# A change to a kernel

A Trainium2 kernel in Tile. Each change is traced through the code before it is run; then its result is given, and at the end why.

## The inputs

From the reference program:

~~~python
kernel_name = 'mk_prb_d1_jaxref_r8_73d949'
_drawn_inputs = setup_inputs
def setup_inputs(seed: int=0):
    np.random.seed(seed)
    _w = jnp.asarray
    def _L0_attn_setup():
        import jax, jax.numpy as jnp
        import numpy as np
        from math import sqrt
        ROPE_BASE = 6000.0
        def _rope_tables(seq_len, rope_dim, dtype):
            inv_freq = 1.0 / ROPE_BASE ** (jnp.arange(0, rope_dim, 2, dtype=jnp.float32) / rope_dim)
            t = jnp.arange(seq_len, dtype=jnp.float32)
            freqs = jnp.outer(t, inv_freq)
            emb = jnp.concatenate([freqs, freqs], axis=-1)
            return (jnp.cos(emb).astype(dtype), jnp.sin(emb).astype(dtype))
        def _rotate_half(x):
            x1, x2 = jnp.split(x, 2, axis=-1)
            return jnp.concatenate([-x2, x1], axis=-1)
        key = jax.random.key(seed)
        k1, k2, k3 = jax.random.split(key, 3)
        B, S, D = (2, 256, 128)
        H, DK = (16, 64)
        x = jax.random.normal(k1, (B, S, D), dtype=jnp.float32)
        W_qkv = jax.random.normal(k2, (3, H, DK, D), dtype=jnp.float32) * 0.02
        W_o = jax.random.normal(k3, (D, H * DK), dtype=jnp.float32) * 0.02
        return {'x': x, 'W_qkv': W_qkv, 'W_o': W_o}
    _L0_attn_in = _L0_attn_setup()
    def _L0_ffn_setup():
        import jax, jax.numpy as jnp
        import numpy as np
        TOP_K = 2
        key = jax.random.key(seed)
        ks = jax.random.split(key, 5)
        B, T, D, F, E = (2, 256, 128, 512, 8)
        x = jax.random.normal(ks[0], (B, T, D), dtype=jnp.float32)
        router_w = jax.random.normal(ks[1], (D, E + 1), dtype=jnp.float32) * 0.02
        router_b = jax.random.normal(ks[2], (E + 1,), dtype=jnp.float32) * 0.02
        w1 = jax.random.normal(ks[3], (E, D, F), dtype=jnp.float32) * 0.02
        w2 = jax.random.normal(ks[4], (E, F, D), dtype=jnp.float32) * 0.02
        return {'x': x, 'router_w': router_w, 'router_b': router_b, 'w1': w1, 'w2': w2}
    _L0_ffn_in = _L0_ffn_setup()
    _d = {'L0_attn_x': _L0_attn_in['x'], 'L0_attn_W_qkv': _L0_attn_in['W_qkv'], 'L0_attn_W_o': _L0_attn_in['W_o'], 'L0_ffn_router_w': _L0_ffn_in['router_w'], 'L0_ffn_router_b': _L0_ffn_in['router_b'], 'L0_ffn_w1': _L0_ffn_in['w1'], 'L0_ffn_w2': _L0_ffn_in['w2']}
    _x0 = _d['L0_attn_x']
    _d['L0_attn_x'] = jax.random.normal(jax.random.fold_in(jax.random.key(seed), 1), (32, 256, 128), dtype=_x0.dtype)
    del _x0
    return _d
def setup_inputs(seed=0):
    import zlib
    import numpy as np
    out = dict(_drawn_inputs(seed))
    spreads = {}
    factors = {'L0_ffn_router_b': 4.64,
     'L0_ffn_w1': 5.693,
     'L0_ffn_w2': 5.602,
     'L0_attn_W_qkv': 2.808,
     'L0_attn_W_o': 2.831}
    for name, (base, spread) in spreads.items():
        noise = np.random.default_rng([zlib.crc32(name.encode()), seed]).standard_normal(out[name].shape)
        drawn = base * np.exp(spread * noise) if base else spread * noise
        out[name] = jnp.asarray(drawn.astype(out[name].dtype))
    for name, factor in factors.items():
        out[name] = (out[name] * factor).astype(out[name].dtype)
    return out
~~~

## The kernel

This version passes the check below.

~~~python
import math
from contextlib import ExitStack
import numpy as np
import concourse.bass as bass
import concourse.tile as tile
from concourse import mybir
from concourse.masks import make_identity
from concourse._compat import with_exitstack
F32 = mybir.dt.float32
F32R = mybir.dt.float32r
BF16 = mybir.dt.bfloat16
I32 = mybir.dt.int32
U32 = mybir.dt.uint32
AF = mybir.ActivationFunctionType
ALU = mybir.AluOpType
AX = mybir.AxisListType
PSUM = bass.MemoryType.PSUM
DRAM = bass.MemoryType.DRAM
P = 128
SEQ = 256
D = 128
H = 16
DK = 64
FF = 512
E = 8
E1 = 9
GT = 512
BLK = 512
BIG = 1.0e30
ROPE_BASE = 6000.0
def n_blocks(ntok):
    return 2 * ntok // BLK + E
@with_exitstack
def tile_attention_moe(
    ctx: ExitStack,
    tc: tile.TileContext,
    x: bass.AP,
    wqk: bass.AP,
    wv: bass.AP,
    wo: bass.AP,
    rw: bass.AP,
    rb: bass.AP,
    w1: bass.AP,
    w2: bass.AP,
    rope: bass.AP,
    mask: bass.AP,
    tri: bass.AP,
    iota: bass.AP,
    out: bass.AP,
):
    nc = tc.nc
    NB_, S_, D_ = x.shape
    NTOK = NB_ * S_
    NT = NTOK // P
    NG = NTOK // GT
    NBLK = n_blocks(NTOK)
    NSLOT = NBLK * BLK
    NJ = NTOK // BLK
    xf = x.rearrange("b s d -> (b s) d")
    of = out.rearrange("b s d -> (b s) d")
    def grp(ap, g):
        return ap[g * GT : (g + 1) * GT, :].rearrange("(n p) d -> p n d", p=P)
    dram = ctx.enter_context(tc.tile_pool(name="dram", bufs=1, space=DRAM))
    dr3 = ctx.enter_context(tc.tile_pool(name="dr3", bufs=3, space=DRAM))
    cp = ctx.enter_context(tc.tile_pool(name="cp", bufs=1))
    p1 = ctx.enter_context(tc.tile_pool(name="p1", bufs=1))
    p2 = ctx.enter_context(tc.tile_pool(name="p2", bufs=2))
    p3 = ctx.enter_context(tc.tile_pool(name="p3", bufs=3))
    p4 = ctx.enter_context(tc.tile_pool(name="p4", bufs=4))
    p6 = ctx.enter_context(tc.tile_pool(name="p6", bufs=6))
    psA = ctx.enter_context(tc.tile_pool(name="psA", bufs=2, space=PSUM))
    psS = ctx.enter_context(tc.tile_pool(name="psS", bufs=2, space=PSUM))
    psT = ctx.enter_context(tc.tile_pool(name="psT", bufs=2, space=PSUM))
    psO = ctx.enter_context(tc.tile_pool(name="psO", bufs=1, space=PSUM))
    psY = ctx.enter_context(tc.tile_pool(name="psY", bufs=1, space=PSUM))
    xnd = dram.tile([NTOK, D], F32, name="xnd")
    xnt = dram.tile([NG, P, 2, GT], F32, name="xnt")
    accd = dram.tile([NTOK, D], F32, name="accd")
    xg = dram.tile([NSLOT + NTOK, D], F32, name="xg")
    wsc = dram.tile([E * P, 4 * FF], F32, name="wsc")
    eps = cp.tile([P, 1], F32, name="eps")
    nc.vector.memset(eps, 1e-5)
    warm = cp.tile([P, 1], F32, name="warm")
    nc.scalar.activation(warm, eps, AF.Sqrt)
    ident = cp.tile([P, P], F32, name="ident")
    make_identity(nc, ident)
    rope_sb = cp.tile([P, 2, SEQ], F32, name="rope_sb")
    mask_sb = cp.tile([P, 384], F32, name="mask_sb")
    cosb = rope_sb[:, 0:1, :].to_broadcast([P, 2, SEQ])
    sinb = rope_sb[:, 1:2, :].to_broadcast([P, 2, SEQ])
    def split(hi, lo, src):
        nc.scalar.copy(hi, src)
        nc.vector.tensor_tensor(out=lo, in0=src, in1=hi.bitcast(F32), op=ALU.subtract)
    def mm3(ps, ah, al, bh, bl, first=True, last=True):
        nc.tensor.matmul(ps, ah, bh, start=first, stop=False)
        nc.tensor.matmul(ps, ah, bl, start=False, stop=False)
        nc.tensor.matmul(ps, al, bh, start=False, stop=last)
    NQK = 2 * 2 * 4 * P
    wqk_h = cp.tile([P, NQK], F32R, name="wqk_h")
    wqk_l = cp.tile([P, NQK], F32R, name="wqk_l")
    wv_h = cp.tile([P, H * DK], F32R, name="wv_h")
    wv_l = cp.tile([P, H * DK], F32R, name="wv_l")
    wo_h = cp.tile([P, 8, P], F32R, name="wo_h")
    wo_l = cp.tile([P, 8, P], F32R, name="wo_l")
    rw_h = cp.tile([P, 16], F32R, name="rw_h")
    rw_l = cp.tile([P, 16], F32R, name="rw_l")
    def load_split(hi, lo, src):
        n = src.shape[1]
        t = p2.tile([P, 1024], F32, tag="wt", name="wtmp")
        nc.sync.dma_start(t[:, :n], src)
        for c in range(0, n, 512):
            d = slice(c, min(n, c + 512))
            split(hi[:, d], lo[:, d], t[:, d])
    def wqk_half(hq):
        c = slice(hq * 1024, (hq + 1) * 1024)
        load_split(wqk_h[:, c], wqk_l[:, c], wqk[:, c])
    rwt = cp.tile([P, 16], F32, name="rwt")
    rbb = cp.tile([P, E1], F32, name="rbb")
    def weights_rest():
        nc.vector.memset(rwt, 0.0)
        nc.sync.dma_start(rwt[:, :E1], rw)
        split(rw_h, rw_l, rwt)
        nc.sync.dma_start(rbb, rb.partition_broadcast(P))
        load_split(wo_h.rearrange("p a b -> p (a b)"), wo_l.rearrange("p a b -> p (a b)"), wo)
    tri_sb = cp.tile([P, P], BF16, name="tri_sb")
    ones_sb = cp.tile([P, P], BF16, name="ones_sb")
    NIO = iota.shape[1]
    iota_sb = cp.tile([P, NIO], F32, name="iota_sb")
    def route_constants():
        trit = p2.tile([P, P], F32, tag="trit", name="trit", bufs=1)
        nc.sync.dma_start(trit, tri)
        nc.vector.tensor_copy(tri_sb, trit)
        nc.vector.memset(ones_sb, 1.0)
        nc.sync.dma_start(iota_sb, iota)
    io_e = iota_sb[:, 0:E1]
    io_blk = iota_sb[:, 16 : 16 + NBLK]
    io_thr = iota_sb[:, 16 + NBLK : 16 + NBLK + NJ]
    io_p = iota_sb[:, NIO - 1 : NIO]
    io_tri = iota_sb[:, NIO - 65 : NIO - 1]
    rstd = cp.tile([P, NT], F32, name="rstd")
    mv = cp.tile([P, NT, 2], F32, name="mv")
    def moments(g):
        xt = p3.tile([P, 4, D], F32, tag="xt", name="xt")
        nc.sync.dma_start(xt, grp(xf, g))
        for i in range(4):
            bs = p4.tile([P, 6], F32, tag="bs", name="bs")
            nc.vector.bn_stats(out=bs, in_=xt[:, i, :])
            nc.vector.bn_aggr(out=mv[:, g * 4 + i, :], in_=bs)
        return xt
    def spread(g0, g1):
        sl = slice(g0 * 4, g1 * 4)
        nc.scalar.activation(rstd[:, sl], mv[:, sl, 1], AF.Sqrt, bias=eps)
        nc.vector.reciprocal(rstd[:, sl], rstd[:, sl])
    lg = cp.tile([P, NT, E1], F32, name="lg")
    later = {}
    now = [0]
    def after(n, f):
        later.setdefault(now[0] + n, []).append(f)
    def run_later():
        for f in later.pop(now[0], []):
            f()
    def flush_later():
        while later:
            now[0] += 1
            run_later()
    def norm(g, xt=None):
        if xt is None:
            xt = p3.tile([P, 4, D], F32, tag="xt", name="xt")
            nc.sync.dma_start(xt, grp(xf, g))
        xn = p2.tile([P, 4, D], F32, tag="xn", name="xn")
        for i in range(4):
            t = g * 4 + i
            nc.vector.tensor_scalar(
                out=xn[:, i, :], in0=xt[:, i, :], scalar1=mv[:, t, 0:1], scalar2=rstd[:, t : t + 1],
                op0=ALU.subtract, op1=ALU.mult,
            )
        nc.sync.dma_start(grp(xnd, g), xn)
        return xn
    def turn_x(g, xn):
        ps = psA.tile([P, GT], F32, tag="psA", name="ps_xt")
        for i in range(4):
            nc.tensor.transpose(ps[:, i * P : (i + 1) * P], xn[:, i, :], ident)
        hl = p2.tile([P, 2, GT], F32R, tag="xhl", name="xhl")
        split(hl[:, 0, :], hl[:, 1, :], ps)
        nc.sync.dma_start(xnt[g], hl.bitcast(F32))
        return hl
    def logits(g, hl):
        pl = psA.tile([P, 4, 128], F32, tag="psA", name="ps_lg")
        for i in range(4):
            mm3(pl[:, i, 0:16], hl[:, 0, i * P : (i + 1) * P], hl[:, 1, i * P : (i + 1) * P], rw_h, rw_l)
        nc.vector.tensor_tensor(
            out=lg[:, g * 4 : g * 4 + 4, :], in0=pl[:, :, 0:E1],
            in1=rbb.unsqueeze(1).to_broadcast([P, 4, E1]), op=ALU.add,
        )
    def proj_steps(g, hq, ready=None):
        st = {}
        def load():
            hl = ready
            if hl is None:
                hl = p2.tile([P, 2, GT], F32R, tag="xhl2", name="xhl2")
                nc.sync.dma_start(hl.bitcast(F32), xnt[g])
            st["hl"] = hl
            st["dq"] = dr3.tile([8, DK, 2, GT], F32, tag="dq", name="dq")
            st["r1"] = p2.tile([P, 2, GT], F32, tag="r1", name="r1")
            st["r2"] = p2.tile([P, 2, GT], F32, tag="r2", name="r2")
            st["n"] = p1.tile([P, 2, 2, GT], F32, tag="nn", name="nn")
            st["qk"] = []
            st["v"] = p2.tile([P, 4, 8 * DK], F32, tag="v", name="v")
        def wcols(q, k):
            c = ((hq * 2 + q) * 4 + k) * P
            return wqk_h[:, c : c + P], wqk_l[:, c : c + P]
        def rot(q, k):
            hl = st["hl"]
            wh, wl = wcols(q, k)
            ps = psA.tile([P, 2, SEQ], F32, tag="psA", name="ps_x")
            mm3(ps, wh, wl, hl[:, 0, :], hl[:, 1, :])
            a = p2.tile([P, 2, SEQ], F32, tag=f"ma{k}", name="ma", bufs=1)
            b = p2.tile([P, 2, SEQ], F32, tag=f"mb{k}", name="mb", bufs=1)
            nc.vector.tensor_tensor(out=a, in0=ps, in1=cosb, op=ALU.mult)
            nc.vector.tensor_tensor(out=b, in0=ps, in1=sinb, op=ALU.mult)
            st["x", k] = (a, b)
            if k == 0:
                return
            (x1c, x1s), (x2c, x2s) = st["x", 0], st["x", 1]
            v = lambda t: t[:, q, :].rearrange("p (a b) -> p a b", a=2)
            nc.gpsimd.tensor_tensor(out=v(st["r1"]), in0=x1c, in1=x2s, op=ALU.subtract)
            nc.gpsimd.tensor_tensor(out=v(st["r2"]), in0=x2c, in1=x1s, op=ALU.add)
            if q == 1:
                dv = st["dq"].rearrange("h r a b -> h r (a b)")
                f = lambda t: t.rearrange("p a b -> p (a b)")
                nc.sync.dma_start(dv[:, 0:16, :], f(st["r1"]))
                nc.sync.dma_start(dv[:, 16:32, :], f(st["r2"]))
        def keep(k):
            hl = st["hl"]
            for q in range(2):
                wh, wl = wcols(q, 2 + k)
                ps = psA.tile([P, GT], F32, tag="psA", name="ps_n")
                mm3(ps, wh, wl, hl[:, 0, :], hl[:, 1, :])
                nc.scalar.copy(st["n"][:, k, q, :], ps)
            dv = st["dq"].rearrange("h r a b -> h r (a b)")
            nc.sync.dma_start(dv[4 * k : 4 * k + 4, 32:64, :], st["n"][:, k].rearrange("p a b -> p (a b)"))
            src = st["dq"].rearrange("(j w) r a b -> (w r) j a b", w=2)
            for j in (2 * k, 2 * k + 1):
                qk = p6.tile([P, 2, GT], F32, tag="qk", name="qk")
                nc.sync.dma_start(qk, src[:, j])
                st["qk"].append(qk)
        def val(i):
            hl = st["hl"]
            ps = psA.tile([P, 8 * DK], F32, tag="psA", name="ps_v")
            c = slice(hq * 8 * DK, (hq + 1) * 8 * DK)
            t = slice(i * P, (i + 1) * P)
            mm3(ps, hl[:, 0, t], hl[:, 1, t], wv_h[:, c], wv_l[:, c])
            nc.scalar.copy(st["v"][:, i, :], ps)
        steps = [
            lambda: (load(), rot(0, 0)), lambda: rot(0, 1), lambda: (rot(1, 0), val(0)), lambda: (rot(1, 1), val(1)),
            lambda: keep(0), lambda: keep(1), lambda: val(2), lambda: val(3),
        ]
        return st, steps
    ysum = {}
    class Step:
        pass
    def scores(p):
        qk, t0 = p.st["qk"][p.j], p.b * SEQ
        s = [psS.tile([P, 384], F32, tag="psS", name="ps_s") for _ in range(2)]
        for c in range(2):
            for w in range(2):
                r = slice(w * DK, (w + 1) * DK)
                o = s[w][:, 0:P] if c == 0 else s[w][:, P:384]
                nc.tensor.matmul(
                    o, qk[r, 0, t0 + c * P : t0 + (c + 1) * P], qk[r, 1, t0 : t0 + (c + 1) * P],
                    start=True, stop=True,
                )
        nm = p4.tile([P, 4], F32, tag="nm", name="nm")
        p.sm = p4.tile([P, 4], F32, tag="sm", name="sm")
        p.pr = []
        for w in range(2):
            e = p6.tile([P, 384], F32, tag="pr", name="pr")
            p.pr.append(e)
            for c in range(2):
                q = slice(0, P) if c == 0 else slice(P, 384)
                k = slice(2 * w + c, 2 * w + c + 1)
                nc.vector.tensor_tensor_reduce(
                    out=s[w][:, q], in0=s[w][:, q], in1=mask_sb[:, q], scale=-0.125, scalar=3.0e38,
                    op0=ALU.add, op1=ALU.min, accum_out=nm[:, k],
                )
                nc.scalar.activation(e[:, q], s[w][:, q], AF.Exp, bias=nm[:, k], scale=-1.0, accum_out=p.sm[:, k])
    def flip(p):
        rs = p4.tile([P, 4], F32, tag="rs", name="rs")
        nc.vector.reciprocal(rs, p.sm)
        p.et = []
        for w in range(2):
            e = p.pr[w]
            for c in range(2):
                q = slice(0, P) if c == 0 else slice(P, 384)
                nc.vector.tensor_scalar(
                    out=e[:, q], in0=e[:, q], scalar1=rs[:, 2 * w + c : 2 * w + c + 1], scalar2=None, op0=ALU.mult
                )
            pt = psT.tile([P, 384], F32, tag="psT", name="ps_t")
            for c in range(3):
                nc.tensor.transpose(pt[:, c * P : (c + 1) * P], e[:, c * P : (c + 1) * P], ident)
            et = p4.tile([P, 384], F32, tag="et", name="et")
            nc.scalar.copy(et, pt)
            p.et.append(et)
    def mix_in(p):
        st, j, b, t0 = p.st, p.j, p.b, p.b * SEQ
        if b == 0:
            st["o"] = psO.tile([P, GT], F32, tag="psO", name="ps_o")
        po, v = st["o"], st["v"]
        for w in range(2):
            et = p.et[w]
            oo = po[w * DK : (w + 1) * DK, t0 : t0 + SEQ]
            hc = (2 * j + w) * DK
            nc.tensor.matmul(oo, v[:, 2 * b, hc : hc + DK], et[:, 0:SEQ], start=True, stop=False)
            nc.tensor.matmul(oo[:, P:], v[:, 2 * b + 1, hc : hc + DK], et[:, SEQ:], start=False, stop=True)
        if b == 1:
            oh = p2.tile([P, GT], F32R, tag="oh", name="oh")
            ol = p2.tile([P, GT], F32R, tag="ol", name="ol")
            split(oh, ol, po)
            after(1, lambda: project(p.g, p.hq * 4 + j, oh, ol))
    def project(g, c, oh, ol):
        if c == 0:
            ysum[g] = psY.tile([P, GT], F32, tag="psY", name="ps_y")
        mm3(ysum[g], wo_h[:, c, :], wo_l[:, c, :], oh, ol, first=c == 0, last=c == 7)
        if c == 7:
            ys = p2.tile([P, GT], F32, tag="ys", name="ys")
            nc.scalar.copy(ys, ysum.pop(g))
            after(1, lambda: finish(g, ys))
    def finish(g, ys):
        ps = psA.tile([P, 4, P], F32, tag="psA", name="ps_at")
        for i in range(4):
            nc.tensor.transpose(ps[:, i, :], ys[:, i * P : (i + 1) * P], ident)
        xt = p3.tile([P, 4, D], F32, tag="xt", name="xt")
        nc.sync.dma_start(xt, grp(xf, g))
        nc.vector.tensor_tensor(out=xt, in0=xt, in1=ps, op=ALU.add)
        nc.sync.dma_start(grp(accd, g), xt)
    gate = cp.tile([P, NT, 2], F32, name="gate")
    slot = cp.tile([P, 2, NT], I32, name="slot")
    bidx = cp.tile([P, NBLK], I32, name="bidx")
    zero = cp.tile([P, D], F32, name="zero")
    def zero_step(i):
        def f():
            if i == 0:
                nc.vector.memset(zero, 0.0)
            ins = nc.sync.dma_start(
                xg[i * 8 * P : (i + 1) * 8 * P, :].rearrange("(n p) d -> p n d", p=P),
                zero.unsqueeze(1).to_broadcast([P, 8, D]),
            )
            tc.keep_in_program_order(ins)
        return f
    def expert_step(e):
        def f():
            t = p2.tile([P, 2, FF], F32, tag="wt", name="ewt")
            nc.sync.dma_start(t[:, 0, :], w1[e])
            nc.sync.dma_start(t[:, 1, :], w2[e])
            hl = p2.tile([P, 2, 2, FF], F32R, tag="wt", name="ehl")
            split(hl[:, 0], hl[:, 1], t)
            nc.sync.dma_start(wsc[e * P : (e + 1) * P, :], hl.bitcast(F32).rearrange("p a b c -> p (a b c)"))
        return f
    rt = {}
    def route_softmax(g0, g1):
        n = (g1 - g0) * 4
        sl = slice(g0 * 4, g1 * 4)
        B3 = [P, n, E1]
        lv = lg[:, sl, :]
        r = p2.tile([P, NT], F32, tag="r_a", name="r_a")
        nc.vector.tensor_reduce(out=r[:, :n], in_=lv, axis=AX.X, op=ALU.max)
        nc.vector.tensor_tensor(out=lv, in0=lv, in1=r[:, :n].unsqueeze(2).to_broadcast(B3), op=ALU.subtract)
        nc.scalar.activation(lv, lv, AF.Exp)
        def second():
            q = p2.tile([P, NT], F32, tag="r_a", name="r_b")
            nc.vector.tensor_reduce(out=q[:, :n], in_=lv, axis=AX.X, op=ALU.add)
            nc.vector.reciprocal(q[:, :n], q[:, :n])
            nc.vector.tensor_tensor(out=lv, in0=lv, in1=q[:, :n].unsqueeze(2).to_broadcast(B3), op=ALU.mult)
        after(1, second)
    tix = cp.tile([P, 2, NT], F32, name="tix")
    def route_top(g):
        tv = p2.tile([P, 4, 8], F32, tag="r_tv", name="r_tv")
        ti = p2.tile([P, 4, 8], U32, tag="r_ti", name="r_ti")
        for i in range(4):
            pv = lg[:, g * 4 + i, :]
            nc.vector.max(out=tv[:, i, :], in_=pv)
            nc.vector.max_index(out=ti[:, i, :], in_max=tv[:, i, :], in_values=pv)
        sl = slice(g * 4, g * 4 + 4)
        nc.vector.tensor_copy(gate[:, sl, :], tv[:, :, 0:2])
        nc.vector.tensor_copy(tix[:, :, sl], ti[:, :, 0:2].rearrange("p a b -> p b a"))
    def route_steps():
        B3 = [P, NT, E1]
        n3 = NT * E1
        ns = {}
        def view(k, i):
            return ns["big"][k][:, i * n3 : (i + 1) * n3].rearrange("p (a b) -> p a b", b=E1)
        def s0():
            ns["big"] = [p2.tile([P, 4 * FF], F32, tag="wt", name="r_big") for _ in range(2)]
            ns["oh"] = oh = [view(0, 1), view(0, 2)]
            for c in range(2):
                nc.vector.tensor_tensor(
                    out=oh[c], in0=tix[:, c, :].unsqueeze(2).to_broadcast(B3),
                    in1=io_e.unsqueeze(1).to_broadcast(B3), op=ALU.is_equal,
                )
        def s1():
            oh = ns["oh"]
            ns["m"] = p1.tile(B3, BF16, tag="r_m", name="r_m")
            nc.vector.tensor_tensor(out=ns["m"], in0=oh[0], in1=oh[1], op=ALU.add)
        HT = min(32, NT)
        def count(dst, lhs):
            def f():
                for a in range(0, NT, HT):
                    ps = psA.tile([P, HT, E1], F32, tag="psA", name="ps_r")
                    nc.tensor.matmul(ps, lhs, ns["m"][:, a : a + HT, :], start=True, stop=True)
                    nc.vector.tensor_copy(view(*dst)[:, a : a + HT, :], ps)
            return f
        def scan(k, i):
            def f():
                cur = ns.get("cur", view(0, 0))
                nxt = view(1, 1 + i)
                nc.vector.tensor_copy(nxt[:, 0:k, :], cur[:, 0:k, :])
                nc.vector.tensor_tensor(out=nxt[:, k:, :], in0=cur[:, k:, :], in1=cur[:, : NT - k, :], op=ALU.add)
                ns["cur"] = nxt
            return f
        def s2():
            pre, cur, tot = view(1, 0), ns["cur"], view(0, 0)
            nc.vector.tensor_tensor(out=pre, in0=pre, in1=cur, op=ALU.add)
            nc.vector.tensor_tensor(out=pre, in0=pre, in1=tot, op=ALU.subtract)
        def s3():
            cnt = ns["cur"][:, NT - 1, 0:E]
            cmp_ = p1.tile([P, E, NJ], F32, tag="r_cmp", name="r_cmp")
            nc.vector.tensor_tensor(
                out=cmp_, in0=cnt.unsqueeze(2).to_broadcast([P, E, NJ]),
                in1=io_thr.unsqueeze(1).to_broadcast([P, E, NJ]), op=ALU.is_gt,
            )
            nb = p1.tile([P, E], F32, tag="r_nb", name="r_nb")
            nc.vector.tensor_reduce(out=nb, in_=cmp_, axis=AX.X, op=ALU.add)
            c2 = p1.tile([P, E, E], F32, tag="r_c2", name="r_c2")
            nc.vector.tensor_tensor(
                out=c2, in0=nb.unsqueeze(1).to_broadcast([P, E, E]),
                in1=io_tri.rearrange("p (a b) -> p a b", a=E), op=ALU.mult,
            )
            beg = p1.tile([P, E], F32, tag="r_beg", name="r_beg")
            end = p1.tile([P, E], F32, tag="r_end", name="r_end")
            nc.vector.tensor_reduce(out=beg, in_=c2, axis=AX.X, op=ALU.add)
            nc.vector.tensor_tensor(out=end, in0=beg, in1=nb, op=ALU.add)
            base = p1.tile([P, E1], F32, tag="r_base", name="r_base")
            nc.vector.memset(base, float(NSLOT))
            nc.vector.tensor_scalar(out=base[:, 0:E], in0=beg, scalar1=float(BLK), scalar2=None, op0=ALU.mult)
            ns["base"], ns["end"] = base, end
        def s4():
            pre = view(1, 0)
            nc.vector.tensor_tensor(out=pre, in0=pre, in1=ns["base"].unsqueeze(1).to_broadcast(B3), op=ALU.add)
        def s5(c):
            def f():
                oh = ns["oh"][c]
                t0 = p2.tile([P, NT], F32, tag="r_a", name="r_t0")
                nc.vector.tensor_tensor(out=oh, in0=oh, in1=view(1, 0), op=ALU.mult)
                nc.vector.tensor_reduce(out=t0, in_=oh, axis=AX.X, op=ALU.add)
                nc.vector.tensor_copy(slot[:, c, :], t0)
            return f
        def s6():
            be = ns["big"][0][:, 3 * n3 : 3 * n3 + NBLK * E].rearrange("p (a b) -> p a b", b=E)
            nc.vector.tensor_tensor(
                out=be, in0=io_blk.unsqueeze(2).to_broadcast([P, NBLK, E]),
                in1=ns["end"].unsqueeze(1).to_broadcast([P, NBLK, E]), op=ALU.is_ge,
            )
            ej = p1.tile([P, NBLK], F32, tag="r_ej", name="r_ej")
            nc.vector.tensor_reduce(out=ej, in_=be, axis=AX.X, op=ALU.add)
            nc.vector.tensor_scalar(out=ej, in0=ej, scalar1=float(E - 1), scalar2=float(P), op0=ALU.min, op1=ALU.mult)
            nc.vector.tensor_scalar(out=ej, in0=ej, scalar1=io_p, scalar2=None, op0=ALU.add)
            nc.vector.tensor_copy(bidx, ej)
        out_ = [s0, s1, count((1, 0), tri_sb), count((0, 0), ones_sb)]
        k, i = 1, 0
        while k < NT:
            out_.append(scan(k, i))
            k, i = 2 * k, 1 - i
        return out_ + [s2, s3, s4, s5(0), s5(1), s6]
    scattered = []
    row_dep = mybir.DependencyInfo(mybir.DependencyClass.Sync, mybir.DependencyReason.DATA)
    def scatter_steps(g):
        box = {}
        def one(i):
            if i == 0:
                box["xn"] = p2.tile([P, 4, D], F32, tag="xn", name="xn")
                nc.sync.dma_start(box["xn"], grp(xnd, g))
            t = g * 4 + i
            for c in range(2):
                ins = nc.gpsimd.indirect_dma_start(
                    out=xg[:, :], out_offset=bass.IndirectOffsetOnAxis(ap=slot[:, c, t : t + 1], axis=0),
                    in_=box["xn"][:, i, :], in_offset=None,
                )
                tc.declare_no_dep(ins.ins, group="scatter", reason="every row of xg is written once")
                tc.add_to_no_dep_group("scatter", ins.ins)
                scattered.append(ins.ins.name)
                tc.keep_in_program_order(ins)
        return [lambda i=i: one(i) for i in range(4)]
    def moe():
        wts, xbs, hls, hhs, pys = {}, {}, {}, {}, {}
        def fetch(j):
            wt = p2.tile([P, 2, 2, FF], F32R, tag=("wt", "wt", "v")[j % 3], name="wt")
            wts[j] = wt
            nc.gpsimd.indirect_dma_start(
                out=wt.bitcast(F32).rearrange("p a b c -> p (a b c)"), out_offset=None, in_=wsc[:, :],
                in_offset=bass.IndirectOffsetOnAxis(ap=bidx[:, j : j + 1], axis=0),
            )
        def fetch_x(j):
            xb = p2.tile([P, 4, D], F32, tag="xb", name="xb")
            ins = nc.sync.dma_start(xb, xg[j * BLK : (j + 1) * BLK, :].rearrange("(n p) d -> p n d", p=P))
            xbs[j] = xb
            for name in scattered:
                tc.add_manual_dep(ins.ins, name, row_dep, reason="rows of every scatter")
        def turn(j):
            xb = xbs.pop(j)
            ps = psT.tile([P, BLK], F32, tag="psT", name="ps_xb")
            for i in range(4):
                nc.tensor.transpose(ps[:, i * P : (i + 1) * P], xb[:, i, :], ident)
            hl = p2.tile([P, 2, BLK], F32R, tag="xhl", name="xbl")
            split(hl[:, 0], hl[:, 1], ps)
            hls[j] = hl
        def front(j, f):
            wt, hl = wts[j], hls[j]
            fc = slice(f * P, (f + 1) * P)
            pool, tag = ((psA, "psA"), (psS, "psS"))[f % 2]
            ph = pool.tile([P, BLK], F32, tag=tag, name="ps_h")
            mm3(ph, wt[:, 0, 0, fc], wt[:, 1, 0, fc], hl[:, 0, :], hl[:, 1, :])
            hg = p2.tile([P, BLK], F32, tag="hg", name="hg")
            nc.scalar.activation(hg, ph, AF.Gelu)
            hh = p6.tile([P, 2, BLK], F32R, tag="qk", name="hh")
            nc.vector.tensor_copy(hh[:, 0], hg)
            nc.vector.tensor_tensor(out=hh[:, 1], in0=hg, in1=hh[:, 0].bitcast(F32), op=ALU.subtract)
            hhs[j, f] = hh
        def back(j, f):
            wt, hh = wts[j], hhs.pop((j, f))
            fc = slice(f * P, (f + 1) * P)
            if f == 0:
                pool, tag = ((psY, "psY"), (psO, "psO"))[j % 2]
                pys[j] = pool.tile([P, BLK], F32, tag=tag, name="ps_my")
            mm3(pys[j], wt[:, 0, 1, fc], wt[:, 1, 1, fc], hh[:, 0], hh[:, 1], first=f == 0, last=f == 3)
            if f == 3:
                ys = p2.tile([P, BLK], F32, tag="ys", name="mys")
                nc.scalar.copy(ys, pys.pop(j))
                pys[j] = ys
        def store(j):
            ys = pys.pop(j)
            pt = psT.tile([P, 4, P], F32, tag="psT", name="ps_yt")
            for i in range(4):
                nc.tensor.transpose(pt[:, i, :], ys[:, i * P : (i + 1) * P], ident)
            yt = p2.tile([P, 4, D], F32, tag="oh", name="yt")
            nc.scalar.copy(yt, pt)
            nc.sync.dma_start(xg[j * BLK : (j + 1) * BLK, :].rearrange("(n p) d -> p n d", p=P), yt)
        LAG = 3
        for j in range(min(3, NBLK)):
            fetch(j)
        fetch_x(0)
        fetch_x(1)
        turn(0)
        for i in range(4 * NBLK + LAG + 3):
            j, f = divmod(i, 4)
            if j < NBLK:
                if f == 1 and j + 2 < NBLK:
                    fetch_x(j + 2)
                if f == 1 and j + 1 < NBLK:
                    turn(j + 1)
                front(j, f)
            k = i - LAG
            if 0 <= k < 4 * NBLK:
                back(*divmod(k, 4))
                if k % 4 == 3 and k // 4 + 3 < NBLK:
                    fetch(k // 4 + 3)
            k -= 2
            if k >= 0 and k % 4 == 3:
                store(k // 4)
    def combine_steps(g):
        box = {}
        def one(i):
            if i == 0:
                box["ac"] = p3.tile([P, 4, D], F32, tag="xt", name="xt")
                nc.sync.dma_start(box["ac"], grp(accd, g))
            if i % 2 == 0:
                box[i // 2] = p2.tile([P, 2, 2, D], F32, tag=("xb", "hg")[i // 2], name="yy")
            t = g * 4 + i
            for c in range(2):
                ins = nc.gpsimd.indirect_dma_start(
                    out=box[i // 2][:, i % 2, c, :], out_offset=None, in_=xg[:, :],
                    in_offset=bass.IndirectOffsetOnAxis(ap=slot[:, c, t : t + 1], axis=0),
                )
        def add(i):
            ac, yy = box["ac"], box[i // 2]
            t = g * 4 + i
            for c in range(2):
                ins = nc.vector.scalar_tensor_tensor(
                    out=ac[:, i, :], in0=yy[:, i % 2, c, :], scalar=gate[:, t, c : c + 1], in1=ac[:, i, :],
                    op0=ALU.mult, op1=ALU.add,
                )
                tc.keep_in_program_order(ins)
            if i == 3:
                nc.sync.dma_start(grp(of, g), ac)
        return [lambda i=i: one(i) for i in range(4)], [lambda i=i: add(i) for i in range(4)]
    ctx.enter_context(tc.manual_schedule(engines={mybir.EngineType.PE}))
    x0 = moments(0)
    spread(0, 1)
    wqk_half(0)
    nc.sync.dma_start(rope_sb, rope)
    hl0 = turn_x(0, norm(0, x0))
    units = [(g, hq) for g in range(NG) for hq in range(2)]
    sts, todo = {}, []
    sts[0], steps = proj_steps(*units[0], ready=hl0)
    steps[0]()
    steps[1]()
    load_split(wv_h, wv_l, wv)
    steps[2]()
    nc.sync.dma_start(mask_sb, mask)
    for f in steps[3:]:
        f()
    wqk_half(1)
    sts[1], todo = proj_steps(*units[1], ready=hl0)
    weights_rest()
    logits(0, hl0)
    flow = []
    for u, (g, hq) in enumerate(units):
        for j in range(4):
            for b in range(2):
                p = Step()
                p.u, p.g, p.hq, p.j, p.b = u, g, hq, j, b
                flow.append(p)
    NF = len(flow)
    MID = 11 * NF // 16 + 2
    def norm_flow(g):
        xn = norm(g)
        def second():
            hl = turn_x(g, xn)
            after(2, lambda: logits(g, hl))
        after(2, second)
    def tick(i):
        if i < NF:
            p = flow[i]
            p.st = sts[p.u]
            scores(p)
        if todo:
            todo.pop(0)()
        if 0 <= i - 2 < NF:
            mix_in(flow[i - 2])
        run_later()
        if 0 <= i - 1 < NF:
            flip(flow[i - 1])
    early = []
    bounds = [1, 3, 6, 10, NG]
    for a, b in zip(bounds, bounds[1:]):
        early += [lambda g=g: moments(g) for g in range(a, b)]
        early.append(lambda a=a, b=b: spread(a, b))
        for g in range(a, b):
            early += [lambda g=g: norm_flow(g), None]
            if g > 2 and g % 2:
                early += [None] * 3
    early += [None, None, lambda: route_softmax(0, NG // 2), None, lambda: route_softmax(NG // 2, NG), None]
    tops = [lambda g=g: route_top(g) for g in range(NG)]
    early += tops + route_steps() + [None]
    for g in range(NG):
        early += scatter_steps(g)
    side = [expert_step(e) for e in range(E)] + [route_constants] + [zero_step(i) for i in range((NSLOT + NTOK) // P // 8)]
    late, lgrp, addq = [], [], []
    for g in range(NG):
        fetches, adds = combine_steps(g)
        late += fetches
        lgrp += [g] * 4
        addq += adds
    nlate, nadd = 0, 0
    LAGC = 5
    for i in range(NF + 2):
        u, k = divmod(i, 8)
        if i == MID:
            flush_later()
            while early:
                f = early.pop(0)
                if f:
                    f()
            moe()
        if k == 0 and 0 < u < len(units) - 1:
            sts[u + 1], todo = proj_steps(*units[u + 1])
        if i < MID and side and i >= 20 and i % 2 == 0:
            side.pop(0)()
        if i < MID:
            n = -(-len(early) // (MID - i))
            for _ in range(n):
                f = early.pop(0)
                if f:
                    f()
        else:
            if k >= 2 and nlate < len(late) and i >= 16 * (lgrp[nlate] + 1) + 8:
                late[nlate]()
                nlate += 1
            if nlate - nadd > LAGC:
                addq[nadd]()
                nadd += 1
        now[0] = i
        tick(i)
    flush_later()
    while nadd < len(addq):
        if nlate < len(late):
            late[nlate]()
            nlate += 1
        addq[nadd]()
        nadd += 1
_INS = ["x", "wqk", "wv", "wo", "rw", "rb", "w1", "w2", "rope", "mask", "tri", "iota"]
def constants(ntok):
    inv = (1.0 / np.float32(ROPE_BASE) ** (np.arange(0, 32, 2, dtype=np.float32) / np.float32(32))).astype(np.float32)
    ang = np.outer(np.arange(SEQ, dtype=np.float32), inv).astype(np.float32)
    rope = np.stack([np.cos(ang), np.sin(ang)]).astype(np.float32)
    rope = np.ascontiguousarray(np.tile(rope.transpose(2, 0, 1), (8, 1, 1)))
    dm = np.triu(np.full((P, P), -BIG, np.float32), 1)
    mask = np.concatenate([dm, np.zeros((P, P), np.float32), dm], axis=1)
    tri = np.triu(np.ones((P, P), np.float32), 1)
    nblk, nj = n_blocks(ntok), ntok // BLK
    row = np.zeros(16 + nblk + nj + 65, np.float32)
    row[:E1] = np.arange(E1)
    row[16 : 16 + nblk] = np.arange(nblk)
    row[16 + nblk : 16 + nblk + nj] = np.arange(nj) * BLK
    row[16 + nblk + nj : -1] = np.tril(np.ones((E, E), np.float32), -1).ravel()
    iota = np.tile(row, (P, 1)).astype(np.float32)
    iota[:, -1] = np.arange(P)
    return {"rope": rope, "mask": mask, "tri": tri, "iota": iota}
def layout(L0_attn_x, L0_attn_W_qkv, L0_attn_W_o, L0_ffn_router_w, L0_ffn_router_b, L0_ffn_w1, L0_ffn_w2):
    w = np.asarray(L0_attn_W_qkv)
    qk = w[:2].reshape(2, 2, 8, DK, D)
    parts = [qk[:, :, :, 0:16], qk[:, :, :, 16:32], qk[:, :, 0:4, 32:64], qk[:, :, 4:8, 32:64]]
    qk = np.stack([p.reshape(2, 2, P, D) for p in parts], axis=2)
    wqk = qk.transpose(1, 0, 2, 3, 4).reshape(2 * 2 * 4 * P, D).T
    wv = w[2].reshape(H * DK, D).T
    wo = np.asarray(L0_attn_W_o).T.reshape(8, P, D).transpose(1, 0, 2).reshape(P, 8 * D)
    w2 = np.asarray(L0_ffn_w2).reshape(E, 4, P, D).transpose(0, 2, 1, 3).reshape(E, P, 4 * D)
    d = {
        "x": L0_attn_x, "wqk": wqk, "wv": wv, "wo": wo, "rw": L0_ffn_router_w, "rb": L0_ffn_router_b,
        "w1": L0_ffn_w1, "w2": w2,
    }
    d = {k: np.ascontiguousarray(v) for k, v in d.items()}
    d.update(constants(L0_attn_x.shape[0] * L0_attn_x.shape[1]))
    return d
def kernel(**inputs):
    import concourse.bacc as bacc
    from concourse.bass_utils import run_bass_kernel_spmd
    data = layout(**inputs)
    nc = bacc.Bacc("TRN2", target_bir_lowering=False, num_devices=1)
    arrays, args = {}, []
    for name in _INS:
        a = data[name]
        arrays[f"in_{name}"] = a
        args.append(nc.dram_tensor(f"in_{name}", a.shape, mybir.dt.from_np(a.dtype), kind="ExternalInput").ap())
    shape = data["x"].shape
    args.append(nc.dram_tensor("out_0", shape, F32, kind="ExternalOutput").ap())
    with tile.TileContext(nc) as tc:
        tile_attention_moe(tc, *args)
    r = run_bass_kernel_spmd(nc, [arrays], core_ids=[0])
    return r.results[0]["out_0"]
~~~

## The check

Each version is built for the chip and then run in the instruction-level simulator with its race detector on. The run must end, and the outputs must be finite and agree with the reference within bounds. A version can fail by a data race, a semaphore race, a deadlock, NaN or inf, wrong values, a read of memory that it has not written, or a refusal by the build. The simulator fills memory that was never written with NaN and refuses most reads of bytes that still belong to an earlier tile. Tile gives a tile its slot at its first write; tiles of one tag take their slots in the order in which the code first writes them, while other ready work may be reordered; a deadlock over slots is found when the kernel is built.

## Change 1, to the kernel above

~~~diff
--- before.py
+++ after.py
@@ -139,14 +139,15 @@
     io_tri = iota_sb[:, NIO - 65 : NIO - 1]
     rstd = cp.tile([P, NT], F32, name="rstd")
     mv = cp.tile([P, NT, 2], F32, name="mv")
-    def moments(g):
+    def load_x(g):
         xt = p3.tile([P, 4, D], F32, tag="xt", name="xt")
         nc.sync.dma_start(xt, grp(xf, g))
+        return xt
+    def moments(g, xt):
         for i in range(4):
             bs = p4.tile([P, 6], F32, tag="bs", name="bs")
             nc.vector.bn_stats(out=bs, in_=xt[:, i, :])
             nc.vector.bn_aggr(out=mv[:, g * 4 + i, :], in_=bs)
-        return xt
     def spread(g0, g1):
         sl = slice(g0 * 4, g1 * 4)
         nc.scalar.activation(rstd[:, sl], mv[:, sl, 1], AF.Sqrt, bias=eps)
@@ -154,19 +155,20 @@
     lg = cp.tile([P, NT, E1], F32, name="lg")
     later = {}
     now = [0]
-    def after(n, f):
-        later.setdefault(now[0] + n, []).append(f)
+    def after(n, f, first=False):
+        q = later.setdefault(now[0] + n, [])
+        q.insert(0, f) if first else q.append(f)
+    held = []
     def run_later():
         for f in later.pop(now[0], []):
             f()
+        if held:
+            held.pop(0)()
     def flush_later():
-        while later:
+        while later or held:
             now[0] += 1
             run_later()
-    def norm(g, xt=None):
-        if xt is None:
-            xt = p3.tile([P, 4, D], F32, tag="xt", name="xt")
-            nc.sync.dma_start(xt, grp(xf, g))
+    def norm(g, xt):
         xn = p2.tile([P, 4, D], F32, tag="xn", name="xn")
         for i in range(4):
             t = g * 4 + i
@@ -176,18 +178,22 @@
             )
         nc.sync.dma_start(grp(xnd, g), xn)
         return xn
-    def turn_x(g, xn):
+    def turn_x(xn):
         ps = psA.tile([P, GT], F32, tag="psA", name="ps_xt")
         for i in range(4):
             nc.tensor.transpose(ps[:, i * P : (i + 1) * P], xn[:, i, :], ident)
+        return ps
+    def keep_x(g, ps):
         hl = p2.tile([P, 2, GT], F32R, tag="xhl", name="xhl")
         split(hl[:, 0, :], hl[:, 1, :], ps)
         nc.sync.dma_start(xnt[g], hl.bitcast(F32))
         return hl
-    def logits(g, hl):
+    def logits(hl):
         pl = psA.tile([P, 4, 128], F32, tag="psA", name="ps_lg")
         for i in range(4):
             mm3(pl[:, i, 0:16], hl[:, 0, i * P : (i + 1) * P], hl[:, 1, i * P : (i + 1) * P], rw_h, rw_l)
+        return pl
+    def keep_logits(g, pl):
         nc.vector.tensor_tensor(
             out=lg[:, g * 4 : g * 4 + 4, :], in0=pl[:, :, 0:E1],
             in1=rbb.unsqueeze(1).to_broadcast([P, 4, E1]), op=ALU.add,
@@ -284,10 +290,9 @@
                     op0=ALU.add, op1=ALU.min, accum_out=nm[:, k],
                 )
                 nc.scalar.activation(e[:, q], s[w][:, q], AF.Exp, bias=nm[:, k], scale=-1.0, accum_out=p.sm[:, k])
-    def flip(p):
+    def normalise(p):
         rs = p4.tile([P, 4], F32, tag="rs", name="rs")
         nc.vector.reciprocal(rs, p.sm)
-        p.et = []
         for w in range(2):
             e = p.pr[w]
             for c in range(2):
@@ -295,44 +300,57 @@
                 nc.vector.tensor_scalar(
                     out=e[:, q], in0=e[:, q], scalar1=rs[:, 2 * w + c : 2 * w + c + 1], scalar2=None, op0=ALU.mult
                 )
+    def flip(p):
+        p.pt = []
+        for w in range(2):
             pt = psT.tile([P, 384], F32, tag="psT", name="ps_t")
             for c in range(3):
-                nc.tensor.transpose(pt[:, c * P : (c + 1) * P], e[:, c * P : (c + 1) * P], ident)
+                nc.tensor.transpose(pt[:, c * P : (c + 1) * P], p.pr[w][:, c * P : (c + 1) * P], ident)
+            p.pt.append(pt)
+    def keep_flip(p):
+        p.et = []
+        for w in range(2):
             et = p4.tile([P, 384], F32, tag="et", name="et")
-            nc.scalar.copy(et, pt)
+            nc.scalar.copy(et, p.pt[w])
             p.et.append(et)
     def mix_in(p):
         st, j, b, t0 = p.st, p.j, p.b, p.b * SEQ
         if b == 0:
             st["o"] = psO.tile([P, GT], F32, tag="psO", name="ps_o")
-        po, v = st["o"], st["v"]
+        p.po = po = st["o"]
+        v = st["v"]
         for w in range(2):
             et = p.et[w]
             oo = po[w * DK : (w + 1) * DK, t0 : t0 + SEQ]
             hc = (2 * j + w) * DK
             nc.tensor.matmul(oo, v[:, 2 * b, hc : hc + DK], et[:, 0:SEQ], start=True, stop=False)
             nc.tensor.matmul(oo[:, P:], v[:, 2 * b + 1, hc : hc + DK], et[:, SEQ:], start=False, stop=True)
-        if b == 1:
-            oh = p2.tile([P, GT], F32R, tag="oh", name="oh")
-            ol = p2.tile([P, GT], F32R, tag="ol", name="ol")
-            split(oh, ol, po)
-            after(1, lambda: project(p.g, p.hq * 4 + j, oh, ol))
+    def keep_high(p):
+        p.oh = p2.tile([P, GT], F32R, tag="oh", name="oh")
+        nc.scalar.copy(p.oh, p.po)
+    def keep_low(p):
+        p.ol = p2.tile([P, GT], F32R, tag="ol", name="ol")
+        nc.vector.tensor_tensor(out=p.ol, in0=p.po, in1=p.oh.bitcast(F32), op=ALU.subtract)
+        after(1, lambda: project(p.g, p.hq * 4 + p.j, p.oh, p.ol))
     def project(g, c, oh, ol):
         if c == 0:
             ysum[g] = psY.tile([P, GT], F32, tag="psY", name="ps_y")
         mm3(ysum[g], wo_h[:, c, :], wo_l[:, c, :], oh, ol, first=c == 0, last=c == 7)
         if c == 7:
-            ys = p2.tile([P, GT], F32, tag="ys", name="ys")
-            nc.scalar.copy(ys, ysum.pop(g))
-            after(1, lambda: finish(g, ys))
-    def finish(g, ys):
+            after(1, lambda: keep_y(g))
+    def keep_y(g):
+        ys = p2.tile([P, GT], F32, tag="ys", name="ys")
+        nc.scalar.copy(ys, ysum.pop(g))
+        xt = load_x(g)
+        after(1, lambda: held.append(lambda: finish(g, ys, xt)))
+    def finish(g, ys, xt):
         ps = psA.tile([P, 4, P], F32, tag="psA", name="ps_at")
         for i in range(4):
             nc.tensor.transpose(ps[:, i, :], ys[:, i * P : (i + 1) * P], ident)
-        xt = p3.tile([P, 4, D], F32, tag="xt", name="xt")
-        nc.sync.dma_start(xt, grp(xf, g))
-        nc.vector.tensor_tensor(out=xt, in0=xt, in1=ps, op=ALU.add)
-        nc.sync.dma_start(grp(accd, g), xt)
+        def done():
+            nc.vector.tensor_tensor(out=xt, in0=xt, in1=ps, op=ALU.add)
+            nc.sync.dma_start(grp(accd, g), xt)
+        after(1, done, first=True)
     gate = cp.tile([P, NT, 2], F32, name="gate")
     slot = cp.tile([P, 2, NT], I32, name="slot")
     bidx = cp.tile([P, NBLK], I32, name="bidx")
@@ -592,26 +610,33 @@
             if i == 3:
                 nc.sync.dma_start(grp(of, g), ac)
         return [lambda i=i: one(i) for i in range(4)], [lambda i=i: add(i) for i in range(4)]
-    ctx.enter_context(tc.manual_schedule(engines={mybir.EngineType.PE}))
-    x0 = moments(0)
-    spread(0, 1)
-    wqk_half(0)
-    nc.sync.dma_start(rope_sb, rope)
-    hl0 = turn_x(0, norm(0, x0))
     units = [(g, hq) for g in range(NG) for hq in range(2)]
     sts, todo = {}, []
-    sts[0], steps = proj_steps(*units[0], ready=hl0)
-    steps[0]()
-    steps[1]()
-    load_split(wv_h, wv_l, wv)
-    steps[2]()
-    nc.sync.dma_start(mask_sb, mask)
-    for f in steps[3:]:
-        f()
-    wqk_half(1)
-    sts[1], todo = proj_steps(*units[1], ready=hl0)
-    weights_rest()
-    logits(0, hl0)
+    with tc.manual_schedule(engines={mybir.EngineType.PE}):
+        x0 = load_x(0)
+        moments(0, x0)
+        spread(0, 1)
+        wqk_half(0)
+        nc.sync.dma_start(rope_sb, rope)
+        hl0 = keep_x(0, turn_x(norm(0, x0)))
+        sts[0], steps = proj_steps(*units[0], ready=hl0)
+        steps[0]()
+        steps[1]()
+        load_split(wv_h, wv_l, wv)
+        steps[2]()
+        nc.sync.dma_start(mask_sb, mask)
+        for f in steps[3:]:
+            f()
+        wqk_half(1)
+        sts[1], todo = proj_steps(*units[1], ready=hl0)
+        weights_rest()
+        keep_logits(0, logits(hl0))
+        for g in (1, 2):
+            moments(g, load_x(g))
+        spread(1, 3)
+    ctx.enter_context(
+        tc.manual_schedule(engines={mybir.EngineType.PE, mybir.EngineType.DVE, mybir.EngineType.Activation})
+    )
     flow = []
     for u, (g, hq) in enumerate(units):
         for j in range(4):
@@ -620,35 +645,58 @@
                 p.u, p.g, p.hq, p.j, p.b = u, g, hq, j, b
                 flow.append(p)
     NF = len(flow)
-    MID = 11 * NF // 16 + 2
+    MID = 11 * NF // 16
+    flow[MID:MID] = [None] * 3
+    def moments_flow(g):
+        xt = load_x(g)
+        after(2, lambda: moments(g, xt))
     def norm_flow(g):
-        xn = norm(g)
-        def second():
-            hl = turn_x(g, xn)
-            after(2, lambda: logits(g, hl))
-        after(2, second)
+        xt = load_x(g)
+        def a():
+            xn = norm(g, xt)
+            after(1, lambda: held.append(lambda: b(xn)))
+        def b(xn):
+            ps = turn_x(xn)
+            after(1, lambda: c(ps), first=True)
+        def c(ps):
+            hl = keep_x(g, ps)
+            after(1, lambda: held.append(lambda: d(hl)))
+        def d(hl):
+            pl = logits(hl)
+            after(1, lambda: keep_logits(g, pl), first=True)
+        after(2, a)
+    def at(i):
+        return flow[i] if 0 <= i < len(flow) else None
     def tick(i):
-        if i < NF:
-            p = flow[i]
-            p.st = sts[p.u]
-            scores(p)
+        p0, p1_, p2_, p3_ = at(i), at(i - 1), at(i - 2), at(i - 3)
+        pair = p3_ is not None and p3_.b == 1
+        if p2_:
+            keep_flip(p2_)
+        if pair:
+            keep_high(p3_)
+        if p1_:
+            normalise(p1_)
+        if p0:
+            p0.st = sts[p0.u]
+            scores(p0)
+        if pair:
+            keep_low(p3_)
+        run_later()
         if todo:
             todo.pop(0)()
-        if 0 <= i - 2 < NF:
-            mix_in(flow[i - 2])
-        run_later()
-        if 0 <= i - 1 < NF:
-            flip(flow[i - 1])
+        if p1_:
+            flip(p1_)
+        if p2_:
+            mix_in(p2_)
     early = []
     bounds = [1, 3, 6, 10, NG]
     for a, b in zip(bounds, bounds[1:]):
-        early += [lambda g=g: moments(g) for g in range(a, b)]
-        early.append(lambda a=a, b=b: spread(a, b))
+        if a > 1:
+            early += [lambda g=g: moments_flow(g) for g in range(a, b)] + [None, None]
+            early.append(lambda a=a, b=b: spread(a, b))
         for g in range(a, b):
             early += [lambda g=g: norm_flow(g), None]
-            if g > 2 and g % 2:
-                early += [None] * 3
-    early += [None, None, lambda: route_softmax(0, NG // 2), None, lambda: route_softmax(NG // 2, NG), None]
+    early += [None] * 6 + [lambda: route_softmax(0, NG // 2), None, lambda: route_softmax(NG // 2, NG), None, None]
     tops = [lambda g=g: route_top(g) for g in range(NG)]
     early += tops + route_steps() + [None]
     for g in range(NG):
@@ -662,17 +710,27 @@
         addq += adds
     nlate, nadd = 0, 0
     LAGC = 5
-    for i in range(NF + 2):
-        u, k = divmod(i, 8)
-        if i == MID:
-            flush_later()
+    i = 0
+    while i < len(flow) + 3 or later or held:
+        now[0] = i
+        if i == MID + 3:
+            while later or held:
+                run_later()
+                now[0] += 1
             while early:
                 f = early.pop(0)
                 if f:
                     f()
+            while later or held:
+                run_later()
+                now[0] += 1
+            now[0] = i
             moe()
-        if k == 0 and 0 < u < len(units) - 1:
+        m = i if i < MID else max(MID, i - 3)
+        u, k = divmod(m, 8)
+        if k == 0 and 0 < u < len(units) - 1 and not MID <= i < MID + 3:
             sts[u + 1], todo = proj_steps(*units[u + 1])
+        tick(i)
         if i < MID and side and i >= 20 and i % 2 == 0:
             side.pop(0)()
         if i < MID:
@@ -681,16 +739,14 @@
                 f = early.pop(0)
                 if f:
                     f()
-        else:
-            if k >= 2 and nlate < len(late) and i >= 16 * (lgrp[nlate] + 1) + 8:
+        elif i >= MID + 3:
+            if k >= 2 and nlate < len(late) and m >= 16 * (lgrp[nlate] + 1) + 8:
                 late[nlate]()
                 nlate += 1
             if nlate - nadd > LAGC:
                 addq[nadd]()
                 nadd += 1
-        now[0] = i
-        tick(i)
-    flush_later()
+        i += 1
     while nadd < len(addq):
         if nlate < len(late):
             late[nlate]()
~~~

### Trace

1. The diff, hunk by hunk.
   - `moments` loses its load to `load_x` (tag `xt`, 3 slots). `after` gains `first`, and `held` runs one function per `run_later`.
   - `turn_x`/`keep_x`, `logits`/`keep_logits` and `finish`/`done` split a PE writer of psA from its reader.
   - `flip` becomes `normalise`, `flip`, `keep_flip` (psT, `et`). `mix_in` loses its split to `keep_high`/`keep_low` (psO, `oh`, `ol`). `keep_y` reads psY and loads `xt`.
   - The preamble is PE-manual. After it PE, DVE and Activation all keep code order.
   - MID becomes 176, three `None` entries go into `flow`, and `tick`, `early` and the main loop are reordered.

2. Sizes: NTOK 8192, NG 16, 32 units, NF 256, NBLK 40; `len(flow)` is 259. `early` has 52 + 11 + 16 + 16 + 1 + 64 = 160 entries, below MID = 176. So `n` is 1 per trip and `early` ends at i = 159.

3. With three engines in code order, a deadlock needs a first write whose slot is freed only by something later that depends on it. So liveness in code order is counted per tag.

4. psA, two slots. Does a tile held over a tick starve the projection? A `held` call writes one tile X. Then `rot` with `val`, or `keep`, writes two more, each read at once by DVE or ACT. They recycle the second slot, since slots come from a free pool. X is read next tick by a function placed with `first=True`, before the next `held` call. Only one X lives at a time, because `held.pop(0)()` runs once per tick. `count` also reads each tile at once.

5. psT, two slots: `flip(p1_)` writes two late in tick i, and `keep_flip` opens tick i+1 before the next `flip`. psS: two per tick, finished inside `scores`. psO, one slot: a pair n, n+1 is mixed at ticks n+2 and n+3 and read at n+4 by `keep_high` and `keep_low`. The next pair's `mix_in` is last in tick n+4, so it follows both reads.

6. psY, one slot: the last `project` of group g is at 16g+19 and `keep_y` at 16g+20. The next group's first `project` is at 16g+21. These close.

7. `xt`, three slots. `moments_flow` and `norm_flow` loads live two ticks, so at most two overlap, and `keep_y` adds one: three. In the combine phase group g's `ac` is loaded with nadd = 4g-5, while g-2 still lacks one add. With a `keep_y` tile that could ask for a fourth. Does it hang? The load is a sync DMA, not on a manual engine. The add that frees g-2 is the next one on DVE and does not read the new tile. The load merely waits.

8. Norm chain: load at i, `norm` at i+2, transpose about i+3, `keep_x` i+4, `logits` i+5, `keep_logits` i+6. Flows start every two ticks and need two `held` slots each, so the queue barely backs up. For g = 10..15 the loads are at 40..50. Replaying `held`: b10 43, d10 45, b11 46, b12 47, d11 48, d12 49, b13 50, b14 51, d13 52, d14 53, b15 54 or 55. The finish of group 2 joins at 53. The last `keep_logits` is about 57 or 58; `route_softmax(8,16)` is at 60. So `lg` is written before it is read.

9. `xn` and `xhl`, two slots each. The replay gives at most two live: `a14` at 50 with xn13 still unread until `b13`, for instance. `hl0` is read by unit 1's steps through tick 7; hl1 is written at 4 and read at 5, hl2 written at 7. Two live again.

10. `mv` before `rstd`: g = 3,4,5 load at ticks 4,5,6, moments at 6,7,8, `spread` at 9, norms read at 12 and after. xnt[1] is stored at tick 4 and loaded at 8. Closed by the two `None` entries.

11. The pause. Flow 175 is at tick 175, its `keep_low` at 178, `project` at 179. At i = 179 the drain loop runs with `now[0]` 179, so project, `keep_y`, finish and `done` are all emitted before `moe()`. `proj_steps` is skipped at 176..178 and runs at 179 with m = 176, u = 22. sts[22] was completed in ticks 168..175.

12. Does `moe` lack `qk` slots? All four `qk` tiles of unit 22 are now live, since no score of that unit ran. Two of six remain for `hh`, while LAG = 3 keeps more alive. `hh(i)` on DVE must wait for `back(i-2)`, which PE reaches in iteration i+1 after `front(i+1)`.

13. What does `front(i+1)` need? A psA or psS slot freed by the gelu of i-3, and an `hl` split earlier on DVE. A `turn` before it needs only `xb` and a psT slot freed by earlier copies. `back(i-2)` needs `hh(i-2)`, earlier on DVE. None needs `hh(i)`. ACT is also clear: gelu needs the `hg` of two fronts back, and `keep` of `ys` needs an earlier `back`. For i = 2: `hh(2)` waits for `back(0)` in iteration 3, after `front(3)`, which is free to run. So it stalls without a cycle.

14. `wt` in tag "v": unit 22's `v` holds one slot, and fetches 2, 5, 8 share the other, each issued after the block three before is finished. The unit 23 `v` is first written at tick 181, after `moe`.

15. Scatter after zero: the 28 zero steps end at i = 92 (20 + 2·36), the first scatter is entry 96. `r_big` uses `wt` from tick 79; the expert steps ended at 34.

16. accd before combine: `done` of group g is at m = 16g+22, but group 2's, behind others in `held`, is at 56 and group 10's in the drain loop at i = 179; combine asks m ≥ 16g+24 and i ≥ MID + 3, and late calls follow `tick`. At the end the loop runs on `later or held`, so group 15's `done` comes before the tail loop, which alone issues its loads. Negative or large flow indices give `None` through `at`.

17. Operands: no PSUM operand reaches Pool or DMA, and the split subtract reads one PSUM input as before. ACT and DVE reads of psO share a bank but Tile serializes two engines on a bank. Sums keep their order.

18. Weighing: the riskiest spots are the two `qk` slots left to `hh` under an in-order DVE, closed by `back(*divmod(k, 4))` depending only on older `hh` tiles, and the held psA tile, closed by `first=True` with one `held.pop` per tick. No fault was found; the forecast is a pass.

Verdict before the run: it passes the check (chance of passing: 82 in 100).

### Result

The version passed the check.

## Why change 1 passed

A near version deadlocked:

~~~text
DeadlockException: Deadlock detected!
Tile xt_1287 (needed by I-1288, InstDMACopy from kernel.py::144) is waiting for a slot of tag 'xt' (without tag= or offset=, a tile's tag is its name) of pool 'p3' (bufs=3); all of that tag's slots are held by xt_1029, xt_872, xt_950.
Tile ps_x_980 (needed by I-981, InstMatmult from kernel.py::95) is waiting for a slot of tag 'psA' of pool 'psA' (bufs=2); all of that tag's slots are held by ps_lg_924, ps_xt_919.
If the tiles on a line above must be live at the same time, raise bufs= for their tag or give some of them another tag.
  line 793, in kernel: with tile.TileContext(nc) as tc:
~~~

From that version to this one (the hunks that bear on the fault; 5 others are left out):

~~~diff
--- before.py
+++ after.py
@@ -156,11 +156,15 @@
     later = {}
     now = [0]
-    def after(n, f):
-        later.setdefault(now[0] + n, []).append(f)
+    def after(n, f, first=False):
+        q = later.setdefault(now[0] + n, [])
+        q.insert(0, f) if first else q.append(f)
+    held = []
     def run_later():
         for f in later.pop(now[0], []):
             f()
+        if held:
+            held.pop(0)()
     def flush_later():
-        while later:
+        while later or held:
             now[0] += 1
             run_later()
@@ -339,5 +343,5 @@
         nc.scalar.copy(ys, ysum.pop(g))
         xt = load_x(g)
-        after(1, lambda: finish(g, ys, xt))
+        after(1, lambda: held.append(lambda: finish(g, ys, xt)))
     def finish(g, ys, xt):
         ps = psA.tile([P, 4, P], F32, tag="psA", name="ps_at")
@@ -347,5 +351,5 @@
             nc.vector.tensor_tensor(out=xt, in0=xt, in1=ps, op=ALU.add)
             nc.sync.dma_start(grp(accd, g), xt)
-        after(1, done)
+        after(1, done, first=True)
     gate = cp.tile([P, NT, 2], F32, name="gate")
     slot = cp.tile([P, 2, NT], I32, name="slot")
@@ -647,17 +655,17 @@
         def a():
             xn = norm(g, xt)
-            after(1, lambda: b(xn))
+            after(1, lambda: held.append(lambda: b(xn)))
         def b(xn):
             ps = turn_x(xn)
-            after(1, lambda: c(ps))
+            after(1, lambda: c(ps), first=True)
         def c(ps):
             hl = keep_x(g, ps)
-            after(1, lambda: d(hl))
+            after(1, lambda: held.append(lambda: d(hl)))
         def d(hl):
             pl = logits(hl)
-            after(1, lambda: keep_logits(g, pl))
+            after(1, lambda: keep_logits(g, pl), first=True)
         after(2, a)
     def at(i):
-        return flow[i] if 0 <= i < NF else None
+        return flow[i] if 0 <= i < len(flow) else None
     def tick(i):
         p0, p1_, p2_, p3_ = at(i), at(i - 1), at(i - 2), at(i - 3)
@@ -674,7 +682,7 @@
         if pair:
             keep_low(p3_)
+        run_later()
         if todo:
             todo.pop(0)()
-        run_later()
         if p1_:
             flip(p1_)
~~~

The easiest place to break is psA, with `bufs=2`, once PE, DVE and Activation all keep code order. `turn_x`, `logits` and `finish` each leave a psA tile unread until the next tick, while the projection needs a slot every time `todo.pop(0)()` runs.

In the near version, `b` and `d` went straight through `after`. Norm flows start two ticks apart, so one group's `d` and the next group's `b` fell in the same tick and left two psA tiles live. The next tick ran `todo.pop(0)()` before `run_later()`. `rot` therefore asked for a third tile ahead of the readers that free a slot, and its own DVE reads stood before those readers in code order. The message shows this: `ps_x_980` waits while `ps_lg_924` and `ps_xt_919` hold both slots. The waiting `xt_1287` is likely a consequence, its holders' readers being stuck too.

Here `held.pop(0)()` starts at most one such tile a tick, and `run_later` calls that tile's reader, at the head of the next tick's list by `first=True`, before it starts the next one. `run_later()` before `todo.pop(0)()` puts that reader ahead of the projection, which keeps the second slot for itself. The deciding rule, a slot count along fixed engine orders, comes from the code and the message.

On a chip. No chip run of this version is shown, and a pass in the simulator leaves that open.

The trace in hindsight. The forecast was right. Step 4 decided it, with the near version's mechanism in reverse, though it did not name the move of `run_later()` ahead of `todo.pop(0)()`. By the slot count that move alone would not do, since `b` and `d` of one tick would still hold both slots; with one held tile at a time the projection has the second slot in either order. Step 18 gives `first=True` too much credit: `run_later` empties the tick's list before `held.pop(0)()` in any case, and nothing in that list writes psA. Recounted and agreeing: 160 `early` entries (52 + 11 + 16 + 16 + 1 + 64), last zero step at trip 92 against the first scatter at entry 96, last `keep_logits` at 57 against `route_softmax` at 60, `project` at 179, and, for all groups but 2 and 10, group g's `done` at m = 16g + 22 against combine at 16g + 24. The result settles the doubts about a fourth `xt` tile (step 7) and the two `qk` slots left for `hh` (steps 12 and 13) for the build and the simulator."}

To carry over. When a change fixes code order on several engines and leaves a PSUM tile unread until a later tick, count the live tiles of its tag at each first write in code order. Check that every reader that frees a slot precedes, on its engine, the work that waits for that slot.
